# A change to a kernel

A Trainium2 kernel in raw Bass. Each change is traced through the code before it is run; then its result is given, and at the end why.

## The kernel

This version passes the check below. Parts that the changes do not touch are left out, as marked.

~~~python
import concourse.bass as bass
from concourse import mybir
from contextlib import ExitStack
F32 = mybir.dt.float32
BF16 = mybir.dt.bfloat16
F8 = mybir.dt.float8e4
I32 = mybir.dt.int32
ALU = mybir.AluOpType
ACT = mybir.ActivationFunctionType
AX = mybir.AxisListType.X
P = 125
D = 64
HEADS = 4
# ... lines 14 to 16 left out
BANK = 512
U = 22
BUFS = 3
# ... lines 20 to 42 stand in the diff
        def sb(name, shape, dt=F32):
            return ctx.enter_context(nc.sbuf_tensor(name, shape, dt))
        sems = {}
        def S(name):
            if name not in sems:
                sems[name] = ctx.enter_context(nc.semaphore(name))
            return sems[name]
# ... lines 50 to 56 stand in the diff
        query_table = dram("query_table", [N, HEADS])
        query_start = dram("query_start", [E + N, HEADS])
        srcI = sb("srcI", [P, J + BUFS * U], I32)
        keep = sb("keep", [P, J])
        edge_logit = sb("edge_logit", [P, J, HEADS])
        big = sb("big", [P, J * HEADS])
        spare = sb("spare", [128, N])
        cross_sel = spare[0:P, :]
        X = sb("X", [P, B, D])
        Tflat = sb("Tflat", [P, B * (D + 2 * HEADS)])
        Zflat = sb("Zflat", [P, B * (ROW2 + HEADS)])
        tmpf = sb("tmpf", [P, B * (ROW2 + HEADS + 1)])
# ... lines 69 to 78 left out
        ident = sb("ident", [128, 128])
        ones = sb("ones", [P, P])
        tri = sb("tri", [P, P])
        iotaP = sb("iotaP", [P, P], BF16)
# ... lines 83 to 87 left out
        WE = sb("WE", [128, 2 * (D + HEADS)])
# ... lines 89 to 101 left out
        nt = sb("nt", [P, 4, D])
        endI = sb("endI", [P, B], I32)
        startnI = sb("startnI", [P, B], I32)
        startI = sb("startI", [P, B], I32)
        firstI = sb("firstI", [P, 2], I32)
        nextI = sb("nextI", [P, 2], I32)
# ... lines 108 to 119 stand in the diff
        flagI = sb("flagI", [P, 1], I32)
        rs_in = sb("rs_in", [P, D])
        rs_out = sb("rs_out", [P, D])
        w0 = sb("w0", [P, HEADS])
        mrun = sb("mrun", [P, HEADS, U + 1])
# ... lines 125 to 132 stand in the diff
        hotP, hotB = [], []
        for n in range(2):
            hotP.append(big[:, o:o + HC * P // 2].bitcast(BF16).rearrange("p (j n) -> p j n", j=HC))
            o += HC * P // 2
            hotB.append(big[:, o:o + HC * B // 2].bitcast(BF16).rearrange("p (j n) -> p j n", j=HC))
            o += HC * B // 2
        assert o <= J * HEADS and HC % 2 == 0 and HSTEPS % 2 == 0
        XZ = big[:, 0:B * 2 * D].rearrange("p (b f) -> p b f", b=B)
        query = big[:, :].rearrange("p (j h) -> p j h", h=HEADS)
        dstI = Zflat[:, 0:J].bitcast(I32)
        JH = HIST_CHUNKS * HSTEPS * HC
# ... lines 144 to 157 stand in the diff
        def pairs_of_bytes(t):
            return t.bitcast(BF16)[:, 0:B * P // 2]
        def parts3(w):
            return big[:, 0:B * 3 * w // 2].bitcast(BF16).rearrange("p (b t f) -> p b t f", b=B, t=3)
        ps = ctx.enter_context(nc.psum_tensor("ps", [128, 8, BANK], F32))
# ... lines 163 to 199 left out
            us = LINEARS[name][0]
            return [us[i:i + GROUP] for i in range(0, len(us), GROUP)]
        BIASES = ("L0_gnn_M_b", "L0_gnn_U_b", "L1_gnn_b1", "L1_gnn_b2", "L2_gnn_bias", "L3_gnn_b1", "L3_gnn_gamma1",
# ... lines 203 to 209 stand in the diff
        block = ctx.enter_context(nc.Block())
        @block.sync
        def _(sp):
            dense = [None]
            def load(dst, src, sem="loaded"):
                sp.dma_start(dst, src).then_inc(S(sem), 16)
# ... lines 216 to 219 left out
            sp.wait_ge(S("zeroed"), 1)
# ... lines 221 to 223 left out
            for h in range(2):
                lo, hi = D * h, D * h + D
# ... lines 226 to 239 left out
            for m, name in enumerate(("edge", "key", "query")):
                row = a[f"L2_gnn_attn_{name}"].rearrange("(a h) d -> a (h d)", a=1)
                load(attn[:, m, :], row.to_broadcast([128, D]), "loaded_w")
            for m, name in enumerate(BIASES):
                v = a[name].rearrange("(a n) -> a n", a=1)
                w = v.shape[1]
                load(bias[:, m, 0:w], v.to_broadcast([P, w]), "loaded_w")
# ... lines 247 to 253 stand in the diff
            def gcn_loads(r, src):
                with sp.If(dense[0] == 1):
                    sp.wait_ge(S("parts_ready"), seq(r) + 1)
                    with sp.Fori(0, B // ABUFS) as i:
                        for k in range(ABUFS):
                            sp.wait_ge(S("a_used"), i * ABUFS + (seq(r) * B + k + 1))
                            sp.dma_start(pairs_of_bytes(abuf_space[k]),
                                         adjacency[bass.ds(i * ABUFS + k, 1), :, :].rearrange("a p n -> (a p) n")).then_inc(S(f"a{k}"), 16)
# ... lines 262 to 265 left out
            def load_edges(i, k):
                sp.wait_ge(S("xt_turned"), (i * BUFS + k) * 2 + 2)
                sp.dma_start(chunk3(xe[k % BUFS], D), edges[:, bass.ds(i * (BUFS * U) + k * U, U), :]).then_inc(S(f"xe{k % BUFS}"), 16)
            with sp.Fori(0, HIST_CHUNKS // BUFS) as i:
                for k in range(BUFS):
                    load_edges(i, k)
            load_edges(HIST_CHUNKS // BUFS, 0)
# ... lines 273 to 296 stand in the diff
            gcn_loads(1, T32)
            gcn_loads(2, T32)
            sp.wait_ge(S("table_ready"), 2)
            sp.dma_start(tables[3].rearrange("(b p) f -> p b f", p=P), T72[:, :, 0:ROW2]).then_inc(S("table"), 16)
            sp.dma_start(query_table.rearrange("(b p) f -> p b f", p=P), T72[:, :, ROW2:ROW2 + HEADS]).then_inc(S("query_table"), 16)
            sp.dma_start(query_start[0:E, :].rearrange("(p j) h -> p (j h)", p=P), big[:, :]).then_inc(S("query_zero"), 16)
            sp.wait_ge(S("query_put"), 16 * B)
            sp.dma_start(big[:, :], query_start[0:E, :].rearrange("(p j) h -> p (j h)", p=P)).then_inc(S("query_back"), 16)
            gcn_loads(4, T64)
            gcn_loads(5, T64)
            sp.wait_ge(S("result"), 1)
            sp.dma_start(out.rearrange("(b p) f -> p b f", p=P), X[:, :, :]).then_inc(S("out"), 16)
            sp.wait_ge(S("out"), 16)
        @block.gpsimd
        def _(g):
            g.memset(ident[:, :], 0.0).then_inc(S("pool_const"), 1)
            g.memset(ones[:, :], 1.0).then_inc(S("pool_const"), 1)
            g.iota(iotaP[:, :], pattern=[[1, P]], base=0, channel_multiplier=0, allow_small_or_imprecise_dtypes=True).then_inc(S("pool_const"), 1)
# ... lines 315 to 324 stand in the diff
                            pattern=[[1, P]], channel_multiplier=-1).then_inc(S("pool_const"), 1)
            g.affine_select(out=tri_incl[:, :], in_=ones[:, :], compare_op=ALU.is_ge, fill=0.0, base=0,
                            pattern=[[1, P]], channel_multiplier=-1).then_inc(S("pool_const"), 1)
            g.affine_select(out=shift4[:, :], in_=shift4[:, :], compare_op=ALU.not_equal, fill=1.0, base=1 - WIN,
                            pattern=[[-1, P]], channel_multiplier=1).then_inc(S("pool_const"), 1)
            def gather(dst, table, index, sem):
                g.indirect_dma_start(out=dst, out_offset=None, in_=table,
                                     in_offset=bass.IndirectOffsetOnAxis(ap=index, axis=0)).then_inc(sem, 16)
            def edge_pass(r):
# ... lines 334 to 345 stand in the diff
                g.wait_ge(S("ends_ready"), 1)
                g.wait_ge(PS("z_free", r), seq(r) + 1)
                for b in range(B):
                    gather(v3(Zflat, w)[:, b, :], sums[r], endI[:, b:b + 1], PS("nodes_gathered", r))
            for r in range(6):
                if r == 3:
                    g.wait_ge(S("query_zero"), 16)
                    for b in range(B):
                        g.indirect_dma_start(out=query_start, out_offset=bass.IndirectOffsetOnAxis(ap=startI[:, b:b + 1], axis=0),
                                             in_=T72[:, b, ROW2:ROW2 + HEADS], in_offset=None).then_inc(S("query_put"), 16)
# ... lines 356 to 364 left out
                if r == 0:
                    g.wait_ge(S("spare_free"), 1)
                    g.iota(cross_sel[:, :], pattern=[[1, N]], base=0, channel_multiplier=0,
                           allow_small_or_imprecise_dtypes=True).then_inc(S("cross_iota"), 1)
# ... lines 369 to 371 left out
        def _(pe):
            def linear(name):
                _, w, ncol = LINEARS[name]
                gs, base = groups(name), group_base[name]
                pe.wait_ge(S("in_" + name), 1)
                def turn(n):
# ... lines 378 to 380 left out
                    for i, u in enumerate(gs[n]):
                        last = pe.transpose(ps[:, q % 2, i * P:(i + 1) * P], u, ident[0:P, 0:P])
                    last.then_inc(S("lin_turned"), 1)
                turn(0)
                for n in range(len(gs)):
# ... lines 386 to 391 left out
                    for i in range(len(gs[n])):
                        last = pe.matmul(ps[0:P, 2 + q % 2, i * ncol:(i + 1) * ncol], lin_in[q % 2][:, i, :], w[:, 0:ncol],
                                         start=True, stop=True)
                    last.then_inc(S("lin_done"), 1)
            def crossing(r, rhs):
# ... lines 397 to 399 left out
                for b in range(B):
                    last = pe.matmul(ps[0:P, b // per, (b % per) * w:(b % per + 1) * w], cross_sel[:, b * P:(b + 1) * P], rhs,
                                     start=True, stop=True)
                last.then_inc(PS("cross_out", r), 1)
            def gcn_products(r, rhs):
                w = PASSW[r]
                with pe.If(dense == 1):
                    pe.wait_ge(S("parts_ready"), seq(r) + 1)
                    with pe.Fori(0, B // ABUFS) as i:
                        for k in range(ABUFS):
                            pe.wait_ge(S(f"a{k}"), (i + (seq(r) * (B // ABUFS) + 1)) * 16)
                            pe.wait_ge(S("a_taken"), i * ABUFS + (seq(r) * B + k + 1))
                            pe.sem_inc(S("a_begun"), 1)
                            for b in range(B):
                                last = pe.matmul(ps[0:P, k, 0:3 * w], abuf[k][:, b, :],
                                                 parts3(w)[:, b, :, :].rearrange("p t f -> p (t f)"), start=(b == 0), stop=(b == B - 1))
                            last.then_inc(S("a_used"), 1)
                with pe.Else():
                    crossing(r, rhs)
            def column_sums(n):
# ... lines 420 to 426 stand in the diff
            linear("message")
            pe.wait_ge(S("hist_zero"), 1)
            pe.matmul(ps[0:P, 7, 0:B], hotP[0][:, 0, :], hotB[0][:, 0, :], start=True, stop=False, skip_group_check=True).then_inc(S("hist_begun"), 1)
            pe.sem_inc(S("hot_used"), 2)
            pe.sem_inc(S("xt_turned"), 2 * BUFS)
            pe.sem_inc(S("a_used"), ABUFS)
            def turn_edges(i, k, h):
# ... lines 434 to 437 left out
                for u in HALVES[h]:
                    v = u - HALVES[h][0]
                    last = pe.transpose(ps[:, v // 4, (v % 4) * P:(v % 4 + 1) * P], xe[k % BUFS][:, u * 2 * D:(u + 1) * 2 * D], ident[0:P, 0:P])
                last.then_inc(S("xt_turned"), 1)
            def edge_products(i, k, h):
# ... lines 443 to 445 left out
                for u in HALVES[h]:
                    v = u - HALVES[h][0]
                    last = pe.matmul(ps[0:P, 2 + v // 3, (v % 3) * 136:(v % 3 + 1) * 136], xT[:, u, :], WE[:, :], start=True, stop=True)
                last.then_inc(S("edge_done"), 1)
            def hist(i, k, parts):
                for part in parts:
                    pe.wait_ge(S("hot_ready"), (i * BUFS + k) * HSTEPS + (part + 1))
                    for j in range(HC):
                        last = pe.matmul(ps[0:P, 7, 0:B], hotP[part % 2][:, j, :], hotB[part % 2][:, j, :], start=False, stop=False, skip_group_check=True)
# ... lines 455 to 462 stand in the diff
                    bank = pair_bank(w // 2)
                    hb = winhot[w % 4]
                    for c in range(2):
                        last = pe.matmul(ps[0:P, bank, WIN * B * (w % 2):WIN * B * (w % 2 + 1)],
# ... lines 467 to 474 stand in the diff
                        turn_edges(i, k, 1)
                        side(i, k, SIDE[side is windows][0])
                        edge_products(i, k, 1)
                        turn_edges(i, k + 1, 0)
                        side(i, k, SIDE[side is windows][1])
                        side(i, k, SIDE[side is windows][2])
# ... lines 481 to 487 left out
            pe.wait_ge(S("xt_copied"), 2 * CHUNKS + 2)
# ... lines 489 to 499 left out
            for m in range(6):
                last = pe.matmul(ps[0:P, m // 4, (m % 4) * P:(m % 4 + 1) * P], ones[:, :], v3(tmpf, P, 6)[:, m, :],
                                 start=True, stop=True)
            last.then_inc(S("diag_out"), 1)
# ... lines 504 to 513 left out
        def _(act):
            def linear(name):
                base = group_base[name]
# ... lines 517 to 524 left out
            def root(w=B):
                root_n[0] += 1
                act.wait_ge(S("root_in"), root_n[0])
                act.activation(rs_out[:, 0:w], rs_in[:, 0:w], ACT.Sqrt).then_inc(S("root_out"), 1)
            def expand(r, c, w):
                act.wait_ge(PS("keepc_ready", r), c + (seq(r) * CHUNKS + 1))
                act.copy(run3(factor, w)[:, :, 1:U + 1],
                         keepc[:, :].unsqueeze(1).to_broadcast([P, w, U])).then_inc(PS("factor_ready", r), 1)
            def store_rows(r, i, k, w):
                c = i * BUFS + k
                c1 = c + (seq(r) * CHUNKS + 1)
                act.wait_ge(PS("scanned", r), c1)
                act.wait_ge(PS("stored", r), c1 * 16)
                full = sums[r].shape[1]
                v = chunk3(rows, full)
                if full > w:
                    act.copy(v[:, :, w:full], mrun[:, :, 1:U + 1].rearrange("p h j -> p j h")).then_inc(S("rows_max"), 1)
                    act.wait_ge(S("rows_max"), c + 1)
                act.copy(v[:, :, 0:w], run3(runs, w)[:, :, 1:U + 1].rearrange("p f j -> p j f")).then_inc(PS("rows_ready", r), 1)
                act.wait_ge(PS("rows_ready", r), c + (seq(r) * CHUNKS + 2))
                act.dma_start(rowsof(r, i, k), v).then_inc(PS("stored", r), 16)
            for suffix in ("", "_gcn"):
                act.sem_inc(S("stored" + suffix), 16)
                act.sem_inc(S("rows_ready" + suffix), 1)
            for k in range(BUFS):
                act.sem_inc(S(f"block_stored{k}"), 16)
            act.sem_inc(S("win_copied"), 3)
            act.sem_inc(S("xt_copied"), 1)
            linear("message")
            def copy_turned(i, k, h):
                q = (i * BUFS + k) * 2 + h
                act.wait_ge(S("xt_turned"), q + (2 * BUFS + 1))
                act.wait_ge(S("edge_done"), q + 1)
                n, at = len(HALVES[h]), HALVES[h][0]
                act.copy(xT[:, at:at + 4, :], ps[:, 0, 0:4 * P].rearrange("p (u n) -> p u n", n=P))
                act.copy(xT[:, at + 4:at + n, :], ps[:, 1, 0:(n - 4) * P].rearrange("p (u n) -> p u n", n=P)).then_inc(S("xt_copied"), 1)
            def relu(i, k):
                v = run3(values, D)[:, :, 1:U + 1]
# ... lines 563 to 571 stand in the diff
                    act.sem_inc(S("copy_begun"), 1)
                    act.copy(ablock[k][:, :, 2 * p * WIN:(2 * p + n) * WIN].rearrange("p b (w d) -> p w d b", w=n),
                             ps[0:P, pair_bank(p), 0:n * WIN * B].rearrange("p (w d b) -> p w d b", w=n, d=WIN),
                             saturate=False).then_inc(S("win_copied"), 1)
# ... lines 576 to 596 stand in the diff
                    copy_windows(i, k, WIN_PAIRS[0])
                    check_counts(i, k, 0)
                    copy_windows(i, k, WIN_PAIRS[1])
                    copy_turned(i, k + 1, 0)
                    relu(i, k)
# ... lines 602 to 608 stand in the diff
            dense = act.value_load(flagI[0:1, 0:1], min_val=0, max_val=1)
            act.wait_ge(S("x_fixed"), 1)
            act.copy(XZ[:, :, 0:D], X[:, :, :]).then_inc(S("xz_x"), 1)
            linear("update")
            root()
# ... lines 614 to 623 left out
            with act.Fori(0, ITER) as i:
                for k in range(BUFS):
                    c = i * BUFS + k
                    act.wait_ge(S("expo_in"), c + 1)
                    act.activation(expo[:, :, :, :], expo[:, :, :, :], ACT.Exp).then_inc(S("expo_out"), 1)
                    act.wait_ge(S("expo_out"), c + 1)
                    act.copy(run3(factor, ROW2).rearrange("p (h e) j -> p h e j", h=HEADS)[:, :, :, 1:U + 1],
                             expo[:, 0, :, :].unsqueeze(2).to_broadcast([P, HEADS, AW, U])).then_inc(S("factor_ready"), 1)
# ... lines 632 to 635 left out
            act.activation(Tflat[:, 0:2 * B * HEADS], Tflat[:, 0:2 * B * HEADS], ACT.Exp).then_inc(S("nexp_out"), 1)
# ... lines 637 to 647 left out
        def _(dve):
            done = [0]
            def do(ins):
                done[0] += 1
                ins.then_inc(S("dve"), 1)
                dve.wait_ge(S("dve"), done[0])
            def tell(name, n=1):
                dve.sem_inc(S(name), n)
            TT, TS, STT, CP = dve.tensor_tensor, dve.tensor_scalar, dve.scalar_tensor_tensor, dve.tensor_copy
# ... lines 657 to 669 left out
            dve.wait_ge(S("loaded_idx"), 64)
            do(CP(srcI[:, J:J + BUFS * U], srcI[:, 0:BUFS * U]))
            do(CP(dstF, dstI))
# ... lines 673 to 700 stand in the diff
                lo, hi = D * h, D * h + D
                do(CP(WE[lo:hi, 68 * h:68 * h + D], ps[lo:hi, 1, lo:hi]))
            do(CP(WU[:, :], ps[:, 2, 0:D]))
            for m, (w, t, at, step) in enumerate(((w_edge2, WE, D, 68), (w_node2, WN, D, 72), (w_node2, WN, D + HEADS, 72))):
                do(TT(wtmp[:, :], w[:, :], attn[:, m, :], ALU.mult))
                for h in range(2):
                    lo, hi = D * h, D * h + D
# ... lines 708 to 712 left out
            dve.wait_ge(S("records"), 32)
# ... lines 714 to 747 left out
            def copy_keep(r, i, k):
                TS(keepc[:, :], keep[:, bass.ds(i * (BUFS * U) + k * U, U)], 1.0, None, ALU.mult).then_inc(PS("keepc_ready", r), 1)
            def first_indices():
                for k in range(BUFS):
                    CP(idx[k][:, :], srcI[:, k * U:(k + 1) * U]).then_inc(S("idx_ready"), 1)
                dve.wait_ge(S("idx_ready"), BUFS)
            def next_indices(r, i, k):
                TS(idx[k][:, :], srcI[:, bass.ds(i * (BUFS * U) + (BUFS + k) * U, U)], 1, None, ALU.mult).then_inc(PS("idx_ready", r), 1)
            def scan(r, c, w):
# ... lines 757 to 762 left out
                CP(run3(values, w)[:, :, 0:1], run3(runs, w)[:, :, U:U + 1]).then_inc(PS("carried", r), 1)
                dve.wait_ge(PS("carried", r), gc)
            def finish_sums(r):
                w, n0 = PASSW[r], seq(r) + 1
                dve.wait_ge(PS("rows_ready", r), n0 * CHUNKS + 1)
# ... lines 768 to 776 left out
            def gcn_sums(r, table):
                w, z, n0 = PASSW[r], v3(Zflat, PASSW[r]), seq(r)
                tell("z_free_gcn")
                before = done[0]
                with dve.If(dense[0] == 1):
# ... lines 782 to 787 left out
                    with dve.Fori(0, B // ABUFS) as i:
                        for k in range(ABUFS):
# ... lines 790 to 792 left out
                            part = rows[:, k * D:k * D + w]
                            dve.tensor_reduce(part, ps[0:P, k, 0:3 * w].rearrange("p (t f) -> p f t", t=3), AX, ALU.add).then_inc(S("a_taken"), 1)
                            dve.wait_ge(S("a_taken"), n + (ABUFS + 1))
                            at = bass.ds(i * ABUFS + k, 1)
                            TT(z[:, at, :].rearrange("p a f -> p (a f)"), part, table[:, at, :].rearrange("p a f -> p (a f)"), ALU.add).then_inc(S("z_summed"), 1)
                    dve.wait_ge(S("z_summed"), (n0 + 1) * B + ABUFS)
                    dve.sem_inc(S("dve"), BRANCH - (done[0] - before))
                done[0] = before
                with dve.Else():
# ... lines 802 to 804 left out
                    with dve.Fori(0, ITER) as i:
                        for k in range(BUFS):
                            c = i * BUFS + k
                            copy_keep(r, i, k)
                            dve.wait_ge(PS(f"gathered{k}", r), (i + (n0 * ITER + 1)) * (16 * U))
                            CP(run3(values, w)[:, :, 1:U + 1], chunk3(gath[k], w).rearrange("p j f -> p f j")).then_inc(PS("values_ready", r), 1)
                            dve.wait_ge(PS("values_ready", r), c + (n0 * CHUNKS + 1))
# ... lines 812 to 815 left out
                    dve.sem_inc(S("dve"), BRANCH - (done[0] - before))
# ... lines 817 to 824 left out
            do(dve.memset(check_bias, -float(MAX_COUNT)))
            tell("checked")
            first_indices()
# ... lines 828 to 834 stand in the diff
            def take_edges(i, k, h):
                q = (i * BUFS + k) * 2 + h
                cols = i * (BUFS * U) + k * U
# ... lines 838 to 845 left out
                for bank, at, n in banks:
                    v = ps[0:P, bank, 0:n * 68].rearrange("p (j f) -> p f j", j=n)
                    last = TT(run3(values, D)[:, :, 1 + at:1 + at + n], g3[:, at:at + n, :].rearrange("p j f -> p f j"), v[:, 0:D, :], ALU.add)
                last.then_inc(S("edge_taken"), 1)
                dve.wait_ge(S("edge_taken"), q + 2)
            def hist(i, k, parts):
                for part in parts:
                    n = (i * BUFS + k) * HSTEPS + part
                    dve.wait_ge(S("hot_used"), n + 1)
                    at = bass.ds((i * BUFS + k) * (HSTEPS * HC) + part * HC, HC)
                    TT(hotP[part % 2], pnode[:, at].unsqueeze(2).to_broadcast([P, HC, P]),
# ... lines 857 to 884 stand in the diff
                        steps = SIDE[side is windows]
                        if side is windows:
                            window_keys(i, k)
                        copy_keep(0, i, k)
                        side(i, k, steps[0])
                        take_edges(i, k, 0)
                        side(i, k, steps[1])
                        take_edges(i, k, 1)
# ... lines 893 to 906 stand in the diff
                dve.wait_ge(S("cum_out"), 1)
                tot, before_block, first = nt[:, 0, 0:B], nt[:, 1, 0:B], nt[:, 2, 0:B]
                do(CP(tot, ps[0:P, 7, 128:128 + B]))
                do(dve.tensor_tensor_scan(before_block, ones[:, 0:B], tot, 0.0, ALU.mult, ALU.add))
                do(TT(before_block, before_block, tot, ALU.subtract))
# ... lines 912 to 922 stand in the diff
                tell("ends_ready")
                do(TS(mask[:, :], deg[:, :], 1.0, None, ALU.min))
                do(TT(first, first, mask[:, :], ALU.mult))
                do(TS(tot, mask[:, :], -1.0, 1.0, ALU.mult, ALU.add))
                do(TS(before_block, node_no[:, :], float(E), None, ALU.add))
                do(TT(tot, tot, before_block, ALU.mult))
# ... lines 929 to 932 left out
            dve.wait_ge(S("win_copied"), ABLOCKS * PAIRS_W + 3)
            for k in range(BUFS):
                dve.wait_ge(S(f"block_stored{k}"), 16 * (ABLOCKS // BUFS + 1))
            dve.wait_ge(S("win_done"), ABLOCKS * WINS + 4)
# ... lines 937 to 982 left out
            with dve.Fori(0, ITER) as i:
                for k in range(BUFS):
# ... lines 985 to 991 left out
                    dve.wait_ge(S(f"gathered{k}"), (i + (ITER + 1)) * (16 * U))
# ... lines 993 to 996 left out
                    dve.wait_ge(S("rows_ready"), c + (CHUNKS + 1))
# ... lines 998 to 1001 left out
                    TT(expo[:, 1, :, :], logitT[:, :, :], mrun[:, :, 1:U + 1], ALU.subtract).then_inc(S("expo_in"), 1)
# ... lines 1003 to 1016 left out
                    dve.wait_ge(S("rows_ready"), c + (CHUNKS + 2))
# ... lines 1018 to 1123 left out
~~~

## The check

Each version is built for the chip and then run in the instruction-level simulator with its race detector on. The run must end, and the outputs must be finite and agree with the reference within bounds. A version can fail by a data race, a semaphore race, a deadlock, NaN or inf, wrong values, a read of memory that it has not written, or a refusal by the build. The simulator fills memory that was never written with NaN and refuses most reads of bytes that still belong to an earlier tile. The race detector takes semaphore waits and drains, with what follows from them, as order. Queue order serves between TensorE's matmuls and transposes, except in the row-tile case below; on another engine it does not order a compute instruction's write after an earlier compute instruction's read, whatever the distance. It also counts as data races, when nothing orders them, two engines on one PSUM bank and 32-partition quadrant, reads included; two matmuls from different row tiles of one tiling mode into one bank and quadrant; and two Pool instructions in which different Q7 cores both read or both write the same 16 partitions, the cores being counted from each operand's start partition. A wait on an engine's compute instruction covers its earlier compute instructions. Most reads of SBUF or PSUM bytes last written under another tensor's name are refused, padding included.

## Change 1, to the kernel above

~~~diff
--- before.py
+++ after.py
@@ -20,23 +20,26 @@
 PAIRS = U // 2
 EPS = 1e-5
 WIN = 5
-WIN_EDGES = 256
+STEP = 25
+WIN_EDGES = 2 * P
 WINS = P // WIN
 MAX_COUNT = 15
 ABUFS = 5
-HIST_CHUNKS = 24
+HIST_CHUNKS = 21
+FIRST_BLOCK = 24
 FLAG_AT = 0.5
-HC = 12
-HSTEPS = 6
+HC = 10
+HSTEPS = 8
 AW = HD + 1
 ROW2 = HEADS * AW
 def gnn_kernel(nc, a, out):
     N, E = a["x"].shape[0], a["src"].shape[0]
     B, J = N // P, E // P
     CHUNKS = J // U
+    WGROUPS = N // (WIN * P)
     ITER = CHUNKS // BUFS
-    ABLOCKS = CHUNKS - HIST_CHUNKS
-    assert ABLOCKS >= B and HIST_CHUNKS % BUFS == 0 and HIST_CHUNKS * HSTEPS * HC >= J and WINS * WIN == P
+    ABLOCKS = CHUNKS - FIRST_BLOCK
+    assert ABLOCKS >= B and HIST_CHUNKS % BUFS == 0 and FIRST_BLOCK % BUFS == 0 and HIST_CHUNKS * HSTEPS * HC >= J and WINS * WIN == P
     assert B * P == N and J * P == E and CHUNKS * U == J and ITER * BUFS == CHUNKS
     ctx = ExitStack()
     with ctx:
@@ -50,7 +53,12 @@
         def dram(name, shape):
             return nc.dram_tensor(name, shape, F32, kind="Internal").ap()
         adjacency = nc.dram_tensor("adjacency", [ABLOCKS, P, B * P // 2], BF16, kind="Internal").ap()
-        records = dram("records", [E + WIN_EDGES, 2])
+        SEGS = P // STEP
+        WROWS = E // P * SEGS + 2 * SEGS
+        FILLERS = (WROWS // SEGS + 1) * P - STEP - E
+        assert SEGS * STEP == P and FILLERS % SEGS == 0
+        records = dram("records", [E + FILLERS, 2])
+        wide_records = dram("wide_records", [WROWS, 2 * P])
         start_node = nc.dram_tensor("start_node", [N, 1], I32, kind="Internal").ap()
         tables = [dram(f"table{r}", [N, w]) for r, w in enumerate((D, 32, 32, ROW2, D, D))]
         sums = [dram(f"sums{r}", [E, w]) for r, w in enumerate((D, 32, 32, ROW2 + HEADS, D, D))]
@@ -108,12 +116,11 @@
         edge_ends = sb("edge_ends", [P, 4])
         tri_incl = sb("tri_incl", [P, P])
         shift4 = sb("shift4", [P, P])
-        iotaW = sb("iotaW", [128, WIN * B], BF16)
-        iotaP128 = sb("iotaP128", [128, P], BF16)
-        win_off = sb("win_off", [128, WINS])
-        rec_all = sb("rec_all", [128, BUFS * WINS * 4])
-        rec = [rec_all[:, k * WINS * 4:(k + 1) * WINS * 4].rearrange("p (w c v) -> p w c v", w=WINS, c=2) for k in range(BUFS)]
-        key = sb("key", [128, WINS, 2])
+        iotaW = sb("iotaW", [P, WIN * B], BF16)
+        win_off = sb("win_off", [P, P])
+        winI = sb("winI", [P, 2, WGROUPS], I32)
+        key = sb("key", [P, WINS, 4])
+        small_tiles = sb("small_tiles", [P, 2 * HEADS * U + ROW2 + HEADS + 1])
         checks = sb("checks", [P, 16])
         check_max, check_bias = checks[:, 0:3], checks[:, 15:16]
         check_parts = [checks[:, 3 + 3 * k:6 + 3 * k] for k in range(BUFS)]
@@ -125,8 +132,8 @@
         logit = tri_incl[:, 0:U * HEADS].rearrange("p (j h) -> p j h", h=HEADS)
         keepn = tri_incl[:, U * HEADS:U * HEADS + U]
         logitT = shift4[:, 0:U * HEADS].rearrange("p (h j) -> p h j", h=HEADS)
-        expo = rec_all[0:P, 0:2 * HEADS * U].rearrange("p (t h j) -> p t h j", t=2, h=HEADS)
-        bnd = rec_all[0:P, 2 * HEADS * U:2 * HEADS * U + ROW2 + HEADS + 1]
+        expo = small_tiles[:, 0:2 * HEADS * U].rearrange("p (t h j) -> p t h j", t=2, h=HEADS)
+        bnd = small_tiles[:, 2 * HEADS * U:2 * HEADS * U + ROW2 + HEADS + 1]
         bmax = sb("bmax", [P, 3, HEADS])
         xe = [big[:, k * U * D:(k + 1) * U * D] for k in range(BUFS)]
         o = BUFS * U * D
@@ -144,14 +151,18 @@
         dstF = Zflat[:, JH:JH + J]
         node_half = Zflat[:, 0:JH].bitcast(BF16)
         pnode, bnode = node_half[:, 0:JH], node_half[:, JH:2 * JH]
-        starts = Zflat[0:1, 0:ABLOCKS * WINS].bitcast(I32)
+        RAW = 4 * P
+        raw = [t[:, n * RAW:(n + 1) * RAW].rearrange("p (c j v) -> p c j v", c=2, j=P)
+               for t, count in ((Tflat, 7), (tmpf, WGROUPS - 7)) for n in range(count)]
+        raw_flat = [t[:, n * RAW:(n + 1) * RAW] for t, count in ((Tflat, 7), (tmpf, WGROUPS - 7)) for n in range(count)]
+        keys = Zflat[:, 0:ABLOCKS * WINS * 2].bitcast(BF16)
         edge_rec = Tflat[:, 0:2 * J].rearrange("p (j v) -> p j v", v=2)
         AB4 = B * P // 4 + 1
         ablock_space = [spare[0:P, n * AB4:(n + 1) * AB4] for n in range(BUFS)]
         ablock = [t.bitcast(F8)[:, 0:B * P].rearrange("p (b d) -> p b d", b=B) for t in ablock_space]
         junk = tmpf[:, 0:AB4].bitcast(F8)[:, 0:B * P].rearrange("p (b d) -> p b d", b=B)
         WK = WIN * B + P
-        winhot = [spare[:, 3 * AB4 + n * WK:3 * AB4 + (n + 1) * WK].bitcast(BF16) for n in range(4)]
+        winhot = [spare[0:P, 3 * AB4 + n * WK:3 * AB4 + (n + 1) * WK].bitcast(BF16) for n in range(4)]
         assert BUFS * AB4 + 4 * WK <= N
         abuf_space = [values[:, 0:AB4], factor[:, 0:AB4], runs[:, 0:AB4], gath_all[:, 0:AB4], gath_all[:, AB4:2 * AB4]]
         abuf = [t.bitcast(F8)[:, 0:B * P].rearrange("p (b d) -> p b d", b=B) for t in abuf_space]
@@ -203,7 +214,7 @@
                   "L3_gnn_beta1", "L3_gnn_b2", "L3_gnn_gamma2", "L3_gnn_beta2")
         W_LOADS = 18 + 4 + len(BIASES)
         HALVES = (range(0, 6), range(6, PAIRS))
-        SIDE = ((range(0, 2), range(2, 4), range(4, HSTEPS)), (range(0, 8), range(8, 16), range(16, WINS)))
+        SIDE = ((range(0, 3), range(3, 6), range(6, HSTEPS)), (range(0, 8), range(8, 16), range(16, WINS)))
         PAIRS_W = (WINS + 1) // 2
         def pair_bank(p):
             return 7 if p == PAIRS_W - 1 else 4 + p % 3
@@ -247,7 +258,8 @@
             assert n + 4 + len(BIASES) == W_LOADS
             sp.wait_ge(S("records_ready"), 1)
             load(records[0:E, :].rearrange("(p j) v -> p j v", p=P), edge_rec, "records")
-            load(records[E:E + WIN_EDGES, :].rearrange("(p c) v -> p c v", c=2), key[:, 0:2, :], "records")
+            load(records[E:E + FILLERS, :].rearrange("(p c) v -> p c v", c=SEGS),
+                 key[0:FILLERS // SEGS, 0:SEGS, 0:2], "records")
             def store_table(r, src):
                 sp.wait_ge(PS("table_ready", r), seq(r) + 1)
                 sp.dma_start(tables[r].rearrange("(b p) f -> p b f", p=P), src).then_inc(PS("table", r), 16)
@@ -273,24 +285,14 @@
             sp.wait_ge(S("starts_ready"), 1)
             sp.dma_start(start_node.rearrange("(b p) a -> p b a", p=P), startnI[:, :].unsqueeze(2), allow_slow_non_contiguous=True).then_inc(S("starts_put"), 16)
             sp.wait_ge(S("starts_put"), 16)
-            sp.dma_start(starts[:, 0:N // WIN].unsqueeze(2), start_node.rearrange("(w d) a -> a w d", d=WIN)[:, :, 0:1],
+            sp.dma_start(winI[:, 0, :].unsqueeze(2), start_node.rearrange("(g p d) a -> p g (d a)", g=WGROUPS, p=P)[:, :, 0:1],
                          allow_slow_non_contiguous=True).then_inc(S("starts_back"), 16)
-            sp.wait_ge(S("starts_back"), 16)
-            def load_records(i, k):
-                sp.wait_ge(S("rec_used"), i * BUFS + (k + 1 - HIST_CHUNKS))
-                for w in range(WINS):
-                    at = (i * BUFS - (HIST_CHUNKS - k)) * WINS + w
-                    first = sp.value_load(starts[0:1, bass.ds(at, 1)], min_val=0, max_val=E)
-                    sp.dma_start(rec[k][:, w, :, :].rearrange("p c v -> p (c v)"),
-                                 records[bass.ds(first, WIN_EDGES), :].rearrange("(p c) v -> p (c v)", c=2)).then_inc(S(f"rec{k}"), 16)
             with sp.Fori(HIST_CHUNKS // BUFS, ITER - 1) as i:
                 for k in range(BUFS):
-                    load_records(i, k)
                     load_edges(i, k + 1)
-            for k in range(BUFS):
-                load_records(ITER - 1, k)
-                if k + 1 < BUFS:
-                    load_edges(ITER - 1, k + 1)
+            for k in range(1, BUFS):
+                load_edges(ITER - 1, k)
+            sp.wait_ge(S("xe0"), 16 * ITER)
             sp.sem_inc(S("xe0"), 16)
             sp.wait_ge(S("flag_ready"), 1)
             dense[0] = sp.value_load(flagI[0:1, 0:1], min_val=0, max_val=1)
@@ -315,10 +317,9 @@
             g.iota(iotaB[:, :], pattern=[[1, B]], base=0, channel_multiplier=0, allow_small_or_imprecise_dtypes=True).then_inc(S("pool_const"), 1)
             g.iota(node_no[:, :], pattern=[[P, B]], base=0, channel_multiplier=1, allow_small_or_imprecise_dtypes=True).then_inc(S("pool_const"), 1)
             g.iota(iotaW[:, :], pattern=[[1, WIN * B]], base=0, channel_multiplier=0, allow_small_or_imprecise_dtypes=True).then_inc(S("pool_const"), 1)
-            g.iota(iotaP128[:, :], pattern=[[1, P]], base=0, channel_multiplier=0, allow_small_or_imprecise_dtypes=True).then_inc(S("pool_const"), 1)
-            g.iota(win_off[:, :], pattern=[[WIN * B, WINS]], base=0, channel_multiplier=0, allow_small_or_imprecise_dtypes=True).then_inc(S("pool_const"), 1)
+            g.iota(win_off[:, :], pattern=[[WIN * B, P]], base=0, channel_multiplier=0, allow_small_or_imprecise_dtypes=True).then_inc(S("pool_const"), 1)
             g.memset(shift4[:, :], 0.0).then_inc(S("pool_const"), 1)
-            g.wait_ge(S("pool_const"), 9)
+            g.wait_ge(S("pool_const"), 8)
             g.affine_select(out=ident[:, :], in_=ident[:, :], compare_op=ALU.not_equal, fill=1.0, base=0,
                             pattern=[[-1, 128]], channel_multiplier=1).then_inc(S("pool_const"), 1)
             g.affine_select(out=tri[:, :], in_=ones[:, :], compare_op=ALU.is_gt, fill=0.0, base=0,
@@ -334,12 +335,25 @@
                 w = PASSW[r]
                 r0 = seq(r) * CHUNKS
                 g.wait_ge(PS("table", r), 16 * (seq(r) + 1))
-                with g.Fori(0, ITER) as i:
+                for lo, hi in ((0, FIRST_BLOCK // BUFS), (FIRST_BLOCK // BUFS, ITER)) if r == 0 else ((0, ITER),):
+                    if lo:
+                        gather_windows()
+                    gather_chunks(r, w, r0, lo, hi)
+            def gather_chunks(r, w, r0, lo, hi):
+                with g.Fori(lo, hi) as i:
                     for k in range(BUFS):
                         g.wait_ge(PS("idx_ready", r), i * BUFS + (r0 + k + 1))
                         g.sem_inc(S("gather_begun"), 1)
                         for j in range(U):
                             gather(chunk3(gath[k], w)[:, j, :], tables[r], idx[k][:, j:j + 1], PS(f"gathered{k}", r))
+            def gather_windows():
+                g.wait_ge(S("starts_back"), 16)
+                g.tensor_scalar(winI[:, 1, :], winI[:, 0, :], SEGS, None, ALU.add).then_inc(S("win_index"), 1)
+                g.wait_ge(S("win_index"), 1)
+                g.wait_ge(S("wide_records"), 16 * SEGS)
+                for n in range(WGROUPS):
+                    for c in range(2):
+                        gather(raw_flat[n][:, c * 2 * P:(c + 1) * 2 * P], wide_records, winI[:, c, n:n + 1], S("windows_gathered"))
             def node_gather(r):
                 w = sums[r].shape[1]
                 g.wait_ge(PS("stored", r), 16 * (CHUNKS * (seq(r) + 1) + 1))
@@ -420,7 +434,7 @@
                 pe.wait_ge(S("colsum_in"), n + 1)
                 pe.matmul(ps[0:P, 7, 0:D], ones[:, :], nt[:, 0, :], start=True, stop=True).then_inc(S("colsum_out"), 1)
             pe.wait_ge(S("loaded_w"), 16 * W_LOADS)
-            pe.wait_ge(S("pool_const"), 13)
+            pe.wait_ge(S("pool_const"), 12)
             pe.transpose(ps[:, 0, 0:128], srcG[:, :], ident[:, :])
             pe.transpose(ps[:, 1, 0:128], srcE[:, :], ident[:, :])
             pe.transpose(ps[:, 2, 0:D], srcU[:, :], ident[0:D, 0:D]).then_inc(S("w_turned"), 1)
@@ -455,8 +469,8 @@
                     last.then_inc(S("hot_used"), 1)
             def windows(i, k, ws):
                 for w in ws:
-                    at = (i * BUFS - (HIST_CHUNKS - k)) * WINS + w
-                    pair = (i * BUFS - (HIST_CHUNKS - k)) * PAIRS_W + w // 2
+                    at = (i * BUFS - (FIRST_BLOCK - k)) * WINS + w
+                    pair = (i * BUFS - (FIRST_BLOCK - k)) * PAIRS_W + w // 2
                     pe.wait_ge(S("winhot"), at + 1)
                     if w % 2 == 0:
                         pe.wait_ge(S("win_copied"), pair + 1)
@@ -467,8 +481,20 @@
                                          hb[:, 2 * WIN * B + c * P:2 * WIN * B + (c + 1) * P],
                                          hb[:, c * WIN * B:(c + 1) * WIN * B], start=(c == 0), stop=(c == 1))
                     last.then_inc(S("win_done"), 1)
+            def no_side(i, k, part):
+                pass
+            def turn_windows():
+                pe.wait_ge(S("windows_gathered"), 16 * 2 * WGROUPS)
+                for n in range(WGROUPS):
+                    if n >= 3:
+                        pe.wait_ge(S("keys_taken"), n - 2)
+                    for m in range(4):
+                        last = pe.transpose(ps[0:P, 4 + n % 3, m * P:(m + 1) * P], raw[n][:, m // 2, :, m % 2], ident[0:P, 0:P])
+                    last.then_inc(S("windows_turned"), 1)
             turn_edges(0, 0, 0)
-            for lo, hi, side in ((0, HIST_CHUNKS // BUFS, hist), (HIST_CHUNKS // BUFS, ITER, windows)):
+            for lo, hi, side in ((0, HIST_CHUNKS // BUFS, hist), (HIST_CHUNKS // BUFS, FIRST_BLOCK // BUFS, no_side), (FIRST_BLOCK // BUFS, ITER, windows)):
+                if side is windows:
+                    turn_windows()
                 with pe.Fori(lo, hi) as i:
                     for k in range(BUFS):
                         edge_products(i, k, 0)
@@ -563,9 +589,9 @@
                 act.wait_ge(S("edge_taken"), (i * BUFS + k) * 2 + 3)
                 act.activation(v, v, ACT.Relu).then_inc(S("messages_ready"), 1)
             def copy_windows(i, k, pairs):
-                at = (i * BUFS - (HIST_CHUNKS - k)) * WINS
+                at = (i * BUFS - (FIRST_BLOCK - k)) * WINS
                 if 0 in pairs:
-                    act.wait_ge(S(f"block_stored{k}"), (i - (HIST_CHUNKS // BUFS - 1)) * 16)
+                    act.wait_ge(S(f"block_stored{k}"), (i - (FIRST_BLOCK // BUFS - 1)) * 16)
                 for p in pairs:
                     n = min(2, WINS - 2 * p)
                     act.wait_ge(S("win_done"), at + (2 * p + n + 4))
@@ -576,21 +602,27 @@
             def check_counts(i, k, part):
                 pairs = WIN_PAIRS[part]
                 lo, hi = pairs[0] * 2 * WIN, min((pairs[-1] + 1) * 2, WINS) * WIN
-                act.wait_ge(S("win_copied"), (i * BUFS - (HIST_CHUNKS - k)) * PAIRS_W + (pairs[-1] + 1 + 3))
+                act.wait_ge(S("win_copied"), (i * BUFS - (FIRST_BLOCK - k)) * PAIRS_W + (pairs[-1] + 1 + 3))
                 act.sem_inc(S("copy_begun"), 1)
                 return act.activation(junk[:, :, lo:hi], ablock[k][:, :, lo:hi], ACT.Relu, bias=check_bias,
                                       accum_out=check_parts[k][:, part:part + 1], saturate=False)
             WIN_PAIRS = (range(0, 4), range(4, 8), range(8, PAIRS_W))
+            act.wait_ge(S("records"), 32)
+            for n in range(SEGS):
+                act.dma_start(wide_records.rearrange("(m s) f -> m s f", s=SEGS)[:, n, :],
+                              records[n * STEP:n * STEP + WROWS // SEGS * P, :].rearrange("(m j) v -> m (j v)", j=P)).then_inc(S("wide_records"), 16)
             copy_turned(0, 0, 0)
-            with act.Fori(0, HIST_CHUNKS // BUFS) as i:
-                for k in range(BUFS):
-                    copy_turned(i, k, 1)
-                    expand(0, i * BUFS + k, D)
-                    copy_turned(i, k + 1, 0)
-                    relu(i, k)
-                    store_rows(0, i, k, D)
-            root()
-            with act.Fori(HIST_CHUNKS // BUFS, ITER) as i:
+            for lo, hi in ((0, HIST_CHUNKS // BUFS), (HIST_CHUNKS // BUFS, FIRST_BLOCK // BUFS)):
+                if lo:
+                    root()
+                with act.Fori(lo, hi) as i:
+                    for k in range(BUFS):
+                        copy_turned(i, k, 1)
+                        expand(0, i * BUFS + k, D)
+                        copy_turned(i, k + 1, 0)
+                        relu(i, k)
+                        store_rows(0, i, k, D)
+            with act.Fori(FIRST_BLOCK // BUFS, ITER) as i:
                 for k in range(BUFS):
                     copy_turned(i, k, 1)
                     expand(0, i * BUFS + k, D)
@@ -602,7 +634,7 @@
                     check_counts(i, k, 1)
                     copy_windows(i, k, WIN_PAIRS[2])
                     check_counts(i, k, 2).then_inc(S("checked"), 1)
-                    act.dma_start(adjacency[bass.ds(i * BUFS - (HIST_CHUNKS - k), 1), :, :].rearrange("a p n -> (a p) n"),
+                    act.dma_start(adjacency[bass.ds(i * BUFS - (FIRST_BLOCK - k), 1), :, :].rearrange("a p n -> (a p) n"),
                                   pairs_of_bytes(ablock_space[k])).then_inc(S(f"block_stored{k}"), 16)
                     store_rows(0, i, k, D)
             act.wait_ge(S("flag_ready"), 1)
@@ -673,28 +705,28 @@
             do(TT(keep[:, 1:J], dstF[:, 1:J], dstF[:, 0:J - 1], ALU.is_equal))
             q, rest, off = (spare[0:P, n * J:(n + 1) * J] for n in range(3))
             qI, srcF = tmpf[:, 0:J].bitcast(I32), tmpf[:, J:2 * J]
-            def divide(t, quotient, remainder):
-                do(TS(qI, t, 1.0 / P, -0.496, ALU.mult, ALU.add))
+            def divide(t, quotient, remainder, by, q, qI, rest, off):
+                do(TS(qI, t, 1.0 / by, -0.5 + 0.5 / by, ALU.mult, ALU.add))
                 do(CP(q, qI))
-                do(STT(rest, q, -float(P), t, ALU.mult, ALU.add))
+                do(STT(rest, q, -float(by), t, ALU.mult, ALU.add))
                 do(TS(off, rest, 0.0, None, ALU.is_lt))
                 do(TT(q, q, off, ALU.subtract))
-                do(STT(rest, off, float(P), rest, ALU.mult, ALU.add))
-                do(TS(off, rest, float(P), None, ALU.is_ge))
+                do(STT(rest, off, float(by), rest, ALU.mult, ALU.add))
+                do(TS(off, rest, float(by), None, ALU.is_ge))
                 do(TT(quotient, q, off, ALU.add))
-                do(STT(remainder, off, -float(P), rest, ALU.mult, ALU.add))
+                do(STT(remainder, off, -float(by), rest, ALU.mult, ALU.add))
             do(CP(srcF, srcI[:, 0:J]))
-            divide(srcF, srcF, edge_rec[:, :, 1])
+            divide(srcF, srcF, edge_rec[:, :, 1], P, q, qI, rest, off)
             do(STT(edge_rec[:, :, 0], dstF, float(B), srcF, ALU.mult, ALU.add))
-            do(dve.memset(key[:, 0:2, :], -1.0))
+            do(dve.memset(key[:, :, :], -1.0))
             tell("records_ready")
             do(dve.memset(pnode[:, J:JH], -1.0))
             do(dve.memset(bnode[:, J:JH], -1.0))
-            divide(dstF, bnode[:, 0:J], pnode[:, 0:J])
+            divide(dstF, bnode[:, 0:J], pnode[:, 0:J], P, q, qI, rest, off)
             do(CP(edge_ends[:, 0:1], dstF[:, J - 1:J]))
             do(CP(edge_ends[:, 1:2], nextI[:, 0:1]))
             do(TT(edge_ends[:, 2:3], edge_ends[:, 0:1], edge_ends[:, 1:2], ALU.is_equal))
-            dve.wait_ge(S("pool_const"), 13)
+            dve.wait_ge(S("pool_const"), 12)
             dve.wait_ge(S("w_turned"), 1)
             do(CP(WG[:, :], ps[:, 0, 0:128]))
             for h in range(2):
@@ -828,7 +860,6 @@
             tell("edge_taken")
             tell("edge_done", 2)
             tell("win_done", 4)
-            tell("rec_used", BUFS)
             tell("idx_ready_gcn", BUFS)
             tell("a_taken", ABUFS)
             tell("z_summed", ABUFS)
@@ -857,28 +888,39 @@
                        iotaP[:, :].unsqueeze(1).to_broadcast([P, HC, P]), ALU.is_equal)
                     TT(hotB[part % 2], bnode[:, at].unsqueeze(2).to_broadcast([P, HC, B]),
                        iotaB[:, :].unsqueeze(1).to_broadcast([P, HC, B]), ALU.is_equal).then_inc(S("hot_ready"), 1)
+            def take_keys():
+                do(dve.memset(keys[:, N // WIN * 4:], -1.0))
+                for n in range(WGROUPS):
+                    dve.wait_ge(S("windows_turned"), n + 1)
+                    turned = ps[0:P, 4 + n % 3, 0:4 * P].rearrange("p (c v w) -> p w c v", c=2, v=2)
+                    k4 = keys[:, n * 4 * P:(n + 1) * 4 * P].rearrange("p (w c v) -> p w c v", c=2, v=2)
+                    CP(k4[:, :, :, 1], turned[:, :, :, 1])
+                    STT(k4[:, :, :, 0], turned[:, :, :, 0], -float(n * P * WIN * B), win_off[:, :].unsqueeze(2).to_broadcast([P, P, 2]),
+                        ALU.add, ALU.subtract).then_inc(S("keys_taken"), 1)
+                dve.wait_ge(S("keys_taken"), WGROUPS)
             def window_keys(i, k):
-                n = i * BUFS - (HIST_CHUNKS - k)
-                dve.wait_ge(S(f"rec{k}"), (i - (HIST_CHUNKS // BUFS - 1)) * (16 * WINS))
-                TT(key[:, :, :], rec[k][:, :, :, 0], win_off[:, :].unsqueeze(2).to_broadcast([128, WINS, 2]), ALU.subtract).then_inc(S("keys_ready"), 1)
-                dve.wait_ge(S("keys_ready"), n * 2 + 1)
-                TS(win_off[:, :], win_off[:, :], float(P * B), None, ALU.add).then_inc(S("keys_ready"), 1)
-                dve.wait_ge(S("keys_ready"), n * 2 + 2)
+                n = i * BUFS - (FIRST_BLOCK - k)
+                TS(key[:, :, :].rearrange("p w c -> p (w c)"), keys[:, bass.ds(n * (WINS * 4), WINS * 4)], 1.0, None, ALU.mult).then_inc(S("keys_ready"), 1)
+                dve.wait_ge(S("keys_ready"), n + 1)
             def windows(i, k, ws):
                 for w in ws:
-                    at = (i * BUFS - (HIST_CHUNKS - k)) * WINS + w
+                    at = (i * BUFS - (FIRST_BLOCK - k)) * WINS + w
                     dve.wait_ge(S("win_done"), at + (4 if w == 0 else 1))
                     hb = winhot[w % 4]
                     for c in range(2):
-                        TS(hb[:, c * WIN * B:(c + 1) * WIN * B], iotaW[:, :], key[:, w, c:c + 1], None, ALU.is_equal)
-                        last = TS(hb[:, 2 * WIN * B + c * P:2 * WIN * B + (c + 1) * P], iotaP128[:, :], rec[k][:, w, c, 1:2], None, ALU.is_equal)
+                        TS(hb[:, c * WIN * B:(c + 1) * WIN * B], iotaW[:, :], key[:, w, 2 * c:2 * c + 1], None, ALU.is_equal)
+                        last = TS(hb[:, 2 * WIN * B + c * P:2 * WIN * B + (c + 1) * P], iotaP[:, :], key[:, w, 2 * c + 1:2 * c + 2], None, ALU.is_equal)
                     last.then_inc(S("winhot"), 1)
             def keep_checks(n, k):
                 dve.wait_ge(S("checked"), n + 1)
                 TT(check_max, check_max, check_parts[k], ALU.max).then_inc(S("check_kept"), 1)
                 dve.wait_ge(S("check_kept"), n + 1)
             dve.wait_ge(S("hist_begun"), 1)
-            for lo, hi, side in ((0, HIST_CHUNKS // BUFS, hist), (HIST_CHUNKS // BUFS, ITER, windows)):
+            def no_side(i, k, part):
+                pass
+            for lo, hi, side in ((0, HIST_CHUNKS // BUFS, hist), (HIST_CHUNKS // BUFS, FIRST_BLOCK // BUFS, no_side), (FIRST_BLOCK // BUFS, ITER, windows)):
+                if side is windows:
+                    take_keys()
                 with dve.Fori(lo, hi) as i:
                     for k in range(BUFS):
                         c = i * BUFS + k
@@ -893,14 +935,11 @@
                         next_indices(0, i, k)
                         side(i, k, steps[2])
                         if side is windows:
-                            n = c - HIST_CHUNKS
-                            dve.wait_ge(S("winhot"), n * WINS + WINS)
-                            dve.sem_inc(S("rec_used"), 1)
-                            keep_checks(n, k - 1)
+                            keep_checks(c - FIRST_BLOCK, k - 1)
                         dve.wait_ge(S("messages_ready"), c + 1)
                         scan(0, c, D)
-                if side is windows:
-                    break
+                if side is not hist:
+                    continue
                 dve.wait_ge(S("hot_used"), HIST_CHUNKS * HSTEPS + 2)
                 do(CP(deg[:, :], ps[0:P, 7, 0:B]))
                 tell("cum_in")
@@ -912,11 +951,13 @@
                 do(TT(cum[:, :], ps[0:P, 7, 64:64 + B], before_block, ALU.add))
                 tell("cum_in")
                 do(TT(first, cum[:, :], deg[:, :], ALU.subtract))
-                do(CP(startnI[:, :], first))
-                do(dve.memset(starts, E))
+                before = rs_in[:, 0:B]
+                divide(first, tot, before, STEP, nt[:, 3, 0:B], startnI[:, :], before, rs_out[:, 0:B])
+                do(CP(startnI[:, :], tot))
                 tell("starts_ready")
                 dve.wait_ge(S("cum_out"), 2)
                 do(TT(tot, ps[0:P, 7, 192:192 + B], first, ALU.subtract))
+                do(TT(tot, tot, before, ALU.add))
                 do(TS(tot, tot, float(WIN_EDGES), None, ALU.is_gt))
                 do(dve.tensor_reduce(checks[:, 0:1], tot, AX, ALU.max))
                 do(TS(endI[:, :], cum[:, :], -1.0, 0.0, ALU.add, ALU.max))
~~~

### Trace

**Step 1. Hunks in order.**
- Constants: STEP=25, WIN_EDGES=250, HIST_CHUNKS 24→21, FIRST_BLOCK=24, HC=10, HSTEPS=8; WGROUPS, ABLOCKS.
- DRAM: `records` gets FILLERS, new `wide_records`.
- SBUF: `iotaW` and `win_off` change shape; `winI`, wider `key` and `small_tiles` arrive; `iotaP128` and `rec_all` go.
- `expo` and `bnd` move to `small_tiles`.
- Views: `raw` in Tflat/tmpf, `keys` in Zflat, `winhot` on P rows. SIDE thirds change.
- sync: filler source, `winI` load, record loads removed, a wait on `xe0`.
- Pool: eight first constants, split gather loop, `gather_windows`.
- PE: 12 constants, `no_side`, `turn_windows` in banks 4-6.
- ACT: offsets by FIRST_BLOCK, five wide DMAs, three loops.
- DVE: general `divide`, `take_keys`, new `window_keys`, `rec_used` block removed, cumulative block edited.

**Step 2. Sizes.** `assert BUFS * AB4 + 4 * WK <= N`, the group structure in multiples of 625, ABLOCKS ≥ B and J ≤ 1680 fit B=50, N=6250, CHUNKS=75, J=1650, E=206250. These are inferred, since the input shapes are not printed. Then WGROUPS=10, ABLOCKS=51, ITER=25. The histogram covers 21·8·10=1680≥1650. The end of `hotB` is 4224+2·(625+250)=5974≤6600.

**Step 3. Are the wide rows in bounds and filled?** SEGS=5, WROWS=8250+10=8260, and FILLERS=1653·125−25−206250=350, which is 70 partitions of 5. `records` has 206600 rows. The wide copy for n=4 reads 100 to 100+1652·125=206600, which is exact. Row m·5+s starts at record 125m+25s=25·row. The largest index is 206250/25+5=8255<8260. The fillers come from `key[0:70,0:5,0:2]` after `memset(key, -1.0)`.

**Step 4. Start index.** `divide(first, tot, before, STEP, ...)` biases by −0.48, so remainders 0 and 24 give −0.48 and +0.48 around the floor, with a correction after. The in-place remainder in `before` (rs_in) is read by `TT(tot, tot, before, ALU.add)` before anything printed overwrites it. `rs_out` as scratch could meet ACT's `root`, but `root` waits `root_in`. Its tell is not in the contiguous printed part of this block and must be in left-out lines. The count check end−first+before>250 matches the aligned 250-record window. The printed `do` calls order the steps.

**Step 5. Window layout.** `winI[p,0,g]` takes node 625g+5p. `raw` columns are (c,j,v), four transposes fill columns m·125+p, 500 floats ≤ 512 in a bank, read as `(c v w)`. Key 0 is dst·50+q minus n·31250 minus 250w. In-window values 0..249 are exact in bf16; values from 250 up never round below 250 and negative ones stay negative. Key 1 is 0..124. `keys` columns are window·4, a block takes 100, the last block ends at 5100=51·25·4, and columns 5000..5099 are set to −1. The DVE reads one PSUM tensor and one SBUF tensor in the `STT`, which is legal.

**Step 6. Does the window gather overwrite live Tflat or tmpf?** Seven groups use Tflat[0:3500] of 3600, three use tmpf[0:1500]. `edge_rec` is read by the `records` DMA: ACT waits `records` 32 before issuing the wide copies, and Pool waits `wide_records` 80. The message table in Tflat is read by the table DMA, and Pool waited `table` 16 first. Earlier DVE use is ordered through `starts_ready`, then `starts_back`. ACT's `junk` write in tmpf follows `win_copied`, behind `win_done`, behind PE's turns. The reads of `raw` wait for `windows_gathered` 320 = 20 gathers·16.

**Step 7. Banks 4-6.** n=0,1,2 use 4,5,6. n=3 waits `keys_taken` 1, so bank 4 was read; n=9 waits 7 and returns to bank 4. Can the first window matmul in bank 4 meet DVE's read of group 9? `pe.wait_ge(S("winhot"), at + 1)` is met only after `dve.wait_ge(S("keys_taken"), WGROUPS)` and later DVE work. Closed.

**Step 8. Removed wait `winhot, n*WINS+WINS`.** It used to stand between the last reads of `key` and the next write. Now `window_keys` of the next block overwrites `key`. `take_edges` waits cover windows 0..15 only. `keep_checks` then issues the `check_kept` increment and waits n+1 (block 0: one increment, wait 1), and `scan` ends with a wait on `carried`. A wait on the engine's own later instruction covers the reads of windows 16..24. The same waits cover the `keys` reads. The first `key` write by `window_keys` comes after `dve.wait_ge(S("records"), 32)`.

**Step 9. Zflat.** `keys` takes floats 0..2549 over pnode, bnode and part of dstF. The histogram reads end before `hot_used` 170=168+2 is passed. Pool's node gather waits all `stored`, past the last window. A left-out later reader of dstF cannot be excluded, but the node gather already overwrites Zflat after round 0. The two interleaved writes in `take_keys` touch disjoint elements.

**Step 10. Deadlock?** sync loads chunks 0..20, then 21, then waits `starts_ready`. DVE reaches it after chunk 20, and PE's look-ahead half-turn needs only chunk 21. Then i=7..23 loads 22..72, and the tail 73, 74. `xe0` receives 25 loads, matching 16·25. Pool needs `idx_ready` for chunk 23, given at chunk 20, then turns to the windows; PE and DVE stop there before chunk 24's gather is needed. `rec_used` has no printed waiter left. Constants: eight, then four, match waits of 8 and 12.

**Step 11. PE's left-out lines after its loop.** The DVE's `break` became `if side is not hist: continue`; PE's matching guard is unseen, so a repeat after `no_side` cannot be judged.

**Step 12. ACT offsets and winhot.** Block 0 is i=8: `block_stored` waits 16, the seed; adjacency index 24−24=0. `hb` reuse waits at+1, or at+4 at w=0, for PE as before. Contraction is over 125 rows on both operands.

**Step 13. Space.** Visible growth: key +50, win_off +100, winI +20, against rec_all −51 and iotaP128 −63 words, about +56 words. The full total cannot be formed.

**Step 14. Weighing.** No fault follows from the printed lines. The riskiest access is the next block's write of `key` after the removed wait, closed by `dve.wait_ge(S("check_kept"), n + 1)`; next is the gather into Tflat, closed by the `table` and `wide_records` waits. The remaining risk lies in PE's unseen guard and the space limit. The forecast is a pass.

Verdict before the run: it passes the check (chance of passing: 77 in 100).

### Result

The version passed the check.

## Why change 1 passed

A near version failed with a semaphore race:

~~~text
SemaphoreRace: PE (I-11532) waits for semaphore $109 xe0 >= 400, which can be met by SP (I-201) (incremented it to 400) and also by SP (I-208) (incremented it to 416): on hardware the wait may pass after either.
~~~

From that version to this one:

~~~diff
--- before.py
+++ after.py
@@ -293,4 +293,5 @@
             for k in range(1, BUFS):
                 load_edges(ITER - 1, k)
+            sp.wait_ge(S("xe0"), 16 * ITER)
             sp.sem_inc(S("xe0"), 16)
             sp.wait_ge(S("flag_ready"), 1)
~~~

The riskiest spot is the closing `sp.sem_inc(S("xe0"), 16)`. `xe0` gets 25 edge loads (chunks 0, 3, ... 72), so 400 should mean that chunk 72 landed. The extra 16 makes 416, likely for PE's look-ahead turn past the last chunk, whose wait is not printed.

SP's last printed wait before it, in `load_edges(ITER - 1, 2)`, is `xt_turned` >= 150. Less the seed of 6, that is 144 turns, chunks 0..71. It does not show that chunk 72 landed.

The message names this: PE's wait `xe0 >= 400` can be met by SP (I-201), to 400, or SP (I-208), to 416. `sp.wait_ge(S("xe0"), 16 * ITER)` puts the load's full 400 before the extra increment.

The old kernel had no such line. Its last `load_records` waited `rec_used` 51, 3 seeded plus 48 blocks, through chunk 71. DVE's late windows of chunk 71 need PE's `win_done` from after `turn_edges(i, k + 1, 0)`, which likely holds the `xe0` wait for chunk 72. Removing the record loads removed that order.

The rule is in the message. The Trainium skill's DMA page reports the like for two DMAs in flight on one semaphore: the later one's increments can fill the count before the earlier one's data has landed. Stale data from this hand increment was not run on a chip.

The trace in hindsight. Step 10 met the deciding place: "`xe0` receives 25 loads, matching 16·25". The count is right, but it was used only against deadlock; whether the manual increment right after the loads could help fill that count, and that the new wait orders the two, was not asked. Step 8 closed the `key` reuse soundly, yet step 14 ranked that first. Steps 4, 9, 11 and 13 rested on left-out lines, and step 2 inferred the sizes; the message's 400 and 416 agree with ITER=25. The pass settles the doubts on PE's guard, on space and on a later reader of `dstF` for this check.

To carry over. When a change removes waits from a queue that also raises a DMA's semaphore by hand, check that the manual increment is still ordered after the completion of the last real DMA on that semaphore, or after the wait that counts that DMA.
